# A change to a kernel

A Trainium2 kernel in raw Bass. Each change is traced through the code before it is run; then its result is given, and at the end why.

## The inputs

From the reference program:

~~~python
kernel_name = 'mk_vit_tower_cls_d2_tok_img1024_r4_6027a5'
~~~

The reference program's inputs, by name, type and shape:

~~~text
x: float32 [16, 64, 256, 4]
cls_tok: float32 [1, 1, 256]
L0_tok_Wq_w: float32 [64, 64]
L0_tok_Wq_b: float32 [64]
L0_tok_Wk_w: float32 [64, 64]
L0_tok_Wk_b: float32 [64]
L0_tok_Wv_w: float32 [64, 64]
L0_tok_Wv_b: float32 [64]
L0_tok_w_bias: float32 [256, 256]
L0_tok_out_w: float32 [256, 256]
L0_tok_out_b: float32 [256]
L0_tok_ln_g: float32 [256]
L0_tok_ln_b: float32 [256]
L0_tok_local_mask: bool [256, 256]
L0_attn_W_k: float32 [256, 256]
L0_attn_W_v: float32 [256, 256]
L0_attn_W_q: float32 [256, 256]
L0_ffn_gate_w: float32 [8, 256]
L0_ffn_gate_b: float32 [8]
L0_ffn_w1: float32 [8, 256, 1024]
L0_ffn_b1: float32 [8, 1024]
L0_ffn_w3: float32 [8, 256, 1024]
L0_ffn_b3: float32 [8, 1024]
L0_ffn_w2: float32 [8, 512, 256]
L0_ffn_b2: float32 [8, 256]
L0_ffn_sw1: float32 [256, 1024]
L0_ffn_sb1: float32 [1024]
L0_ffn_sw3: float32 [256, 1024]
L0_ffn_sb3: float32 [1024]
L0_ffn_sw2: float32 [512, 256]
L0_ffn_sb2: float32 [256]
L1_attn_W_Q: float32 [256, 256]
L1_attn_W_K: float32 [256, 256]
L1_attn_W_V: float32 [256, 256]
L1_attn_W_O: float32 [256, 256]
L1_ffn_w_gate: float32 [1024, 256]
L1_ffn_w_up: float32 [1024, 256]
L1_ffn_w_down: float32 [256, 1024]
~~~

## The kernel

This version passes the check below. Parts that the changes do not touch are left out, as marked.

~~~python
from contextlib import ExitStack
import concourse.bass as bass
from concourse import mybir
P = 128
D = 256
NB = 16
L = 256
C = 64
HT = 4
NT = 2 * NB + 2
CLS = 2 * NB
EPS = 1e-5
E = 8
I = 512
MT = 256
# ... lines 16 to 19 left out
MAGIC = 1.5 * 2 ** 23
# ... lines 21 to 27 left out
AX = mybir.AxisListType
LAST = "E"
class Steps:
    def __init__(self, engine, sem, per):
        self.engine, self.sem, self.per, self.base, self.k = engine, sem, per, 0, 0
    def round(self, n):
        assert self.k in (0, self.per), (self.k, self.per)
        self.base, self.k = n * self.per, 0
    def then_wait(self, instruction, passed=None):
        instruction.then_inc(self.sem, 1)
        self.k += 1
        value = self.base + self.k
        if passed:
            if not isinstance(value, int):
                value = self.engine.to_reg(value)
            self.engine.wait_ge(*passed)
        self.engine.wait_ge(self.sem, value)
class Memory:
    def __init__(self, nc, stack, prefix):
        self.nc, self.stack, self.prefix = nc, stack, prefix
    def sb(self, name, shape, dt=F32):
        return self.stack.enter_context(self.nc.sbuf_tensor(self.prefix + name, shape, dt))
    def ps(self, name, shape, dt=F32):
        return self.stack.enter_context(self.nc.psum_tensor(self.prefix + name, shape, dt))
    def sem(self, name):
        return self.nc.alloc_semaphore(self.prefix + name)
# ... lines 54 to 58 left out
def tokenizer(nc, H, args):
    with ExitStack() as stack:
# ... lines 61 to 79 left out
        stats = m.sb("stats", [P, 2, 6])
        mv = m.sb("mv", [P, 2, 2])
        rstd = m.sb("rstd", [P, 2])
# ... lines 83 to 88 left out
        ps_h = m.ps("ps_h", [P, 2, D])
# ... lines 90 to 106 left out
        var_done = m.sem("var_done")
# ... lines 108 to 167 left out
        def _(pe):
            pe.wait_ge(weights_in, 7 * 16)
            def project(i, b, first):
                n = 2 * i + b
                pe.wait_ge(xa_in[b], 16 * i + 16)
                if not first:
                    pe.wait_ge(exps_done, n)
                    pe.wait_ge(mix_done, n)
                for s in range(2):
                    for h in range(HT):
                        last = nc.tensor.matmul(ps_qkv[:, s, h, 0:3 * C], xa[b][:, h, s * P:(s + 1) * P],
                                                wqkv[:, :], start=True, stop=True)
                last.then_inc(qkv_done, 1)
# ... lines 181 to 246 left out
        def _(dve):
# ... lines 248 to 261 left out
            def gate(i, b):
                n = 2 * i + b
                y_chain.round(n)
                dve.wait_ge(nd_done, n + 1)
                y_chain.then_wait(nc.vector.scalar_tensor_tensor(
                    den[:, :, :], eq[b][:, :, :], 1.0, ps_nd[:, :, 1, :], ALU.add, ALU.mult))
                y_chain.then_wait(nc.vector.reciprocal(rec[:, :, :], den[:, :, :]))
                nc.vector.tensor_tensor(y[:, :, :], ps_nd[:, :, 0, :], rec[:, :, :], ALU.mult).then_inc(y_done, 1)
# ... lines 270 to 298 left out
def recurrence(nc, H, xs, args):
    NBLK, BW = 32, 8
    U = 2 * NBLK + 1
    GROUPS = [(0, 33), (33, U)]
    with ExitStack() as stack:
# ... lines 304 to 308 left out
        half = m.sb("half", [P, U])
        stats = m.sb("stats", [P, 2, 6])
        mv = m.sb("mv", [P, 2, 2])
        rstd = m.sb("rstd", [P, 2])
        xn = m.sb("xn", [P, 2, D])
# ... lines 314 to 322 left out
        T = m.sb("T", [P, U, BW, BW])
# ... lines 324 to 326 left out
        th = [m.sb(f"th{b}", [P, U, BW]) for b in range(2)]
# ... lines 328 to 345 left out
        var_done = m.sem("var_done")
# ... lines 347 to 386 left out
        def _(pool):
            for b in range(2):
                pool.sem_inc(out_done[b], 1)
            nc.gpsimd.memset(mhalf[:, :], -0.5).then_inc(consts, 1)
            nc.gpsimd.memset(eps[:, :], EPS).then_inc(consts, 1)
            nc.gpsimd.memset(half[:, :], 0.5).then_inc(consts, 1)
# ... lines 393 to 399 left out
            rstd_steps = Steps(pool, m.sem("pool_rstd"), 1)
            out_steps = Steps(pool, m.sem("pool_out"), 4)
            def root(k):
                rstd_steps.round(k)
                pool.wait_ge(var_done, k + 1)
                rstd_steps.then_wait(nc.gpsimd.tensor_tensor(rstd[:, :], mv[:, :, 1], eps[:, :], ALU.add))
                nc.gpsimd.tensor_tensor(rstd[:, :], rstd[:, :], mhalf[:, :], ALU.pow).then_inc(rstd_done, 1)
            def norm(n):
                pool.wait_ge(ss_done, n + 1)
                nc.gpsimd.tensor_tensor(nrm[:, :], ss[:, :], half[:, :], ALU.pow).then_inc(nrm_done, 1)
            def gate(i, b):
                n = 2 * i + b
                out_steps.round(n)
                pool.wait_ge(gate_done, n + 1)
                out_steps.then_wait(nc.gpsimd.tensor_tensor(o[:, :, :], th[b][:, :, :], sqh[b][:, :, :], ALU.mult))
                out_steps.then_wait(nc.gpsimd.tensor_tensor(o[:, :, :], o[:, :, :], sqh[b][:, :, :], ALU.add))
                out_steps.then_wait(nc.gpsimd.tensor_tensor(o[:, :, :], o[:, :, :], sq[b][:, :, :], ALU.mult))
                tiles = H[:, bass.ds(2 * n, 2), :]
                out_steps.then_wait(nc.gpsimd.tensor_tensor(
                    tiles, tiles, o[:, 0:U - 1, :].rearrange("p (s u) j -> p s (u j)", s=2), ALU.add))
                nc.gpsimd.tensor_copy(ocls[:, bass.ds(n, 1), :], o[0:NBLK, U - 1:U, :]).then_inc(out_done[b], 1)
                pool.wait_ge(out_done[b], i + 2)
# ... lines 422 to 436 left out
        def _(pe):
            pe.wait_ge(ident_done, 1)
            pe.wait_ge(weights_in, 16)
            def project(k):
                pe.wait_ge(xn_done, k + 1)
                for c in range(2):
                    for s in range(2):
                        last = nc.tensor.transpose(ps_xT[:, c, s * P:(s + 1) * P],
                                                   xn[:, s, c * P:(c + 1) * P], ident[:, :])
                last.then_inc(xT_done, 1)
                pe.wait_ge(xT_copied, k + 1)
                pe.wait_ge(kvq_copied, k)
                for s in range(2):
                    for j in range(3):
                        for c in range(2):
                            last = nc.tensor.matmul(ps_kvq[:, s, j, :], xT[:, c, s * P:(s + 1) * P],
                                                    w[:, c, j * D:(j + 1) * D], start=c == 0, stop=c == 1)
                last.then_inc(kvq_done, 1)
# ... lines 455 to 459 left out
        def _(act):
            def copy_xT(k):
                act.wait_ge(xT_done, k + 1)
                nc.scalar.activation(xT[:, :, :], ps_xT[:, :, :], ACT.Copy).then_inc(xT_copied, 1)
# ... lines 464 to 470 left out
            def squash(n, g):
                lo, hi = GROUPS[g]
                act.wait_ge(pre_done[g], n + 1)
                nc.scalar.activation(S[:, lo:hi], S[:, lo:hi], ACT.Tanh).then_inc(tanh_done[g], 1)
            def gate(i, b):
                n = 2 * i + b
                act.wait_ge(sq_done, n + 1)
                act.wait_ge(out_done[b], i + 1)
                nc.scalar.activation(th[b][:, :, :], sq[b][:, :, :], ACT.Tanh, scale=0.5)
                nc.scalar.activation(sqh[b][:, :, :], sq[b][:, :, :], ACT.Copy, scale=0.5).then_inc(gate_done, 1)
            copy_xT(0)
            act.wait_ge(kvq_done, 1)
            nc.scalar.activation(row[:, :].rearrange("p (c d) -> p c d", c=3), ps_kvq[0:1, 0, 0:3, :],
                                 ACT.Copy).then_inc(row_copied, 1)
            act.wait_ge(row_copied, 1)
            act.sem_inc(kvq_copied, 1)
# ... lines 487 to 505 left out
        def _(dve):
            stat_steps = Steps(dve, m.sem("dve_stat"), 1)
            ksq_steps = Steps(dve, m.sem("dve_ksq"), 1)
            kn_steps = Steps(dve, m.sem("dve_kn"), 3)
            pre_steps = [Steps(dve, m.sem(f"dve_pre{g}"), 4) for g in range(2)]
            post_steps = [Steps(dve, m.sem(f"dve_post{g}"), 1) for g in range(2)]
            def normalise(k, tiles):
# ... lines 513 to 515 left out
                stat_steps.then_wait(last, (state_zero, 1))
                for s in range(2):
                    last = nc.vector.bn_aggr(mv[:, s, :], stats[:, s, :])
                last.then_inc(var_done, 1)
# ... lines 520 to 525 left out
            def sums(n, b):
# ... lines 527 to 529 left out
                ksq_steps.then_wait(nc.vector.tensor_tensor(ksq[:, :, :], k, k, ALU.mult))
                nc.vector.tensor_reduce(ss[:, :], ksq[:, :, :], axis=AX.X, op=ALU.add).then_inc(ss_done, 1)
            def unit(n, b):
                kn_steps.round(n)
                dve.wait_ge(nrm_done, n + 1)
                kn_steps.then_wait(nc.vector.tensor_scalar(nrm[:, :], nrm[:, :], 1e-6, None, ALU.add))
                kn_steps.then_wait(nc.vector.reciprocal(rn[:, :], nrm[:, :]))
                kn_steps.then_wait(nc.vector.tensor_tensor(kn[b][:, :, :], kvq[b][:, 0], over(rn[:, :], 2, BW),
                                                           ALU.mult))
            def pre(n, b, g):
# ... lines 540 to 544 left out
                steps.then_wait(nc.vector.tensor_tensor(t, s, over(k, 2, BW), ALU.mult))
                steps.then_wait(nc.vector.tensor_reduce(got[:, lo:hi], t, axis=AX.X, op=ALU.add))
                steps.then_wait(nc.vector.tensor_tensor(delta[:, lo:hi], kvq[b][:, 1, lo:hi], got[:, lo:hi],
                                                        ALU.subtract))
                steps.then_wait(nc.vector.tensor_tensor(t, over(delta[:, lo:hi], 3, BW), over(k, 2, BW), ALU.mult))
                nc.vector.tensor_tensor(s, s, t, ALU.add).then_inc(pre_done[g], 1)
            def post(i, b, g):
# ... lines 552 to 556 left out
                post_steps[g].then_wait(nc.vector.tensor_tensor(t, S[:, lo:hi], over(kvq[b][:, 2, lo:hi], 2, BW),
# ... lines 558 to 593 left out
def route(nc, H, xn, place, share, whose, shared_w, args):
    with ExitStack() as stack:
# ... lines 596 to 608 left out
        stats = m.sb("stats", [P, 2, 6])
        mv = m.sb("mv", [P, 2, 2])
        rstd = m.sb("rstd", [P, 2])
# ... lines 612 to 635 left out
        var_done = m.sem("var_done")
# ... lines 637 to 660 left out
        def _(pool):
# ... lines 662 to 669 left out
            steps = Steps(pool, m.sem("pool_rstd"), 1)
            with pool.Fori(0, PAIRS) as k:
                steps.round(k)
                pool.wait_ge(var_done, k + 1)
                steps.then_wait(nc.gpsimd.tensor_tensor(rstd[:, :], mv[:, :, 1], eps[:, :], ALU.add))
                nc.gpsimd.tensor_tensor(rstd[:, :], rstd[:, :], mhalf[:, :], ALU.pow).then_inc(rstd_done, 1)
# ... lines 676 to 698 left out
        def _(act):
            with act.Fori(0, PAIRS) as k:
# ... lines 701 to 703 left out
                nc.scalar.activation(xT[:, :, :], ps_xT[:, :, :], ACT.Copy).then_inc(xT_copied, 1)
# ... lines 705 to 707 left out
        def _(dve):
            stat_steps = Steps(dve, m.sem("dve_stat"), 1)
            dve.sem_inc(lg_copied, 1)
            dve.wait_ge(consts_in, 6 * 16)
            with dve.Fori(0, PAIRS) as k:
# ... lines 713 to 715 left out
                stat_steps.then_wait(last, (consts_in, 6 * 16))
                for s in range(2):
                    last = nc.vector.bn_aggr(mv[:, s, :], stats[:, s, :])
                last.then_inc(var_done, 1)
# ... lines 720 to 725 left out
                nc.vector.tensor_copy(logits[:, bass.ds(2 * k, 2), :], ps_lg[:, :, :]).then_inc(lg_copied, 1)
            one = Steps(dve, m.sem("dve_route"), 100)
            dve.wait_ge(lg_copied, PAIRS + 1)
            go = one.then_wait
# ... lines 730 to 781 left out
def experts(nc, H, xn, xs, ys, place, share, whose, shared_w, args):
# ... lines 783 to 794 left out
        for half in range(2):
# ... lines 796 to 821 left out
    with ExitStack() as stack:
# ... lines 823 to 834 left out
        th = m.sb("th", [P, MT])
        gate = m.sb("gate", [P, MT])
# ... lines 837 to 845 left out
        w_in = [m.sem(f"w_in{u}") for u in range(2)]
# ... lines 847 to 852 left out
        half_gate = m.sem("half_gate")
        th_done = m.sem("th_done")
# ... lines 855 to 864 left out
        def _(sp):
            sp.dma_start(b2[2][:, :], args["experts_b2"][E:E + 1, :].broadcast_to([P, D])).then_inc(shared_b2_in, 16)
            def load(before, t, after):
# ... lines 868 to 876 left out
                sp.dma_start(wt[t.w][:, :], args["experts"][bass.ds(e, 1)].rearrange("o p n -> (o p) n"))\
                    .then_inc(w_in[t.w], 16)
                if not first:
                    sp.wait_ge(y_copied, t.n - t.gap + 2)
                sp.dma_start(b2[t.w][:, :], args["experts_b2"][bass.ds(e, 1), :].broadcast_to([P, D]))\
                    .then_inc(w_in[t.w], 16)
# ... lines 883 to 885 left out
        def _(pool):
# ... lines 887 to 891 left out
            for t in range(TOKEN_TILES):
                n = P if t < CLS else NB
                for k in range(2):
                    pool.indirect_dma_start(
                        out=xs, out_offset=bass.IndirectOffsetOnAxis(ap=place[k][0:n, t, :], axis=0),
                        in_=xn[0:n, t, :], in_offset=None).then_inc(rows_out, 16)
# ... lines 898 to 909 left out
        def _(pe):
            def turn(t):
                if t.shared:
                    pe.wait_ge(x_taken, t.i + 1)
                else:
                    pe.wait_ge(x_in[t.b], 16 * t.g + 16)
                for c in range(2):
                    for s in range(2):
                        last = nc.tensor.transpose(ps_xT[:, c, s * P:(s + 1) * P],
                                                   xrow[t.b][:, s, c * P:(c + 1) * P], ident[:, :])
                last.then_inc(xT_done, 1)
            def up(t, h, first):
                if h == 0:
                    if not t.shared:
                        pe.wait_ge(w_in[t.w], 32 * t.g + 32)
                    pe.wait_ge(xT_copied, t.n + 1)
                if not first:
                    pe.wait_ge(half_gate, 4 * t.n + h - 1)
                for w in range(2):
                    for k in range(2):
                        for c in range(2):
                            last = nc.tensor.matmul(ps_up[h % 2][:, w, k, :],
                                                    w13[t.w][:, c, w, k, h * P:(h + 1) * P], xT[t.b][:, c, :],
                                                    start=c == 0, stop=c == 1)
                last.then_inc(up_done, 1)
            def down(t):
                pe.wait_ge(h_done, 4 * t.n + 4)
                pe.wait_ge(y_copied, t.n + 1)
                for s in range(2):
                    for h in range(CH):
                        last = nc.tensor.matmul(ps_y[:, s, :], hT[t.b][:, h, s * P:(s + 1) * P], w2[t.w][:, h, :],
                                                start=h == 0, stop=h == CH - 1)
                last.then_inc(down_done, 1)
# ... lines 943 to 956 left out
        def _(act):
            def copy(t):
                act.wait_ge(xT_done, t.n + 1)
                nc.scalar.activation(xT[t.b][:, :, :], ps_xT[:, :, :], ACT.Copy).then_inc(xT_copied, 1)
            def chunk(t, h, first):
                q = 4 * t.n + h
                act.wait_ge(up_done, q + 1)
                if not first:
                    act.wait_ge(half_gate, q)
                for k in range(2):
                    last = nc.scalar.activation(x3[:, k, :], ps_up[h % 2][:, 1, k, :], ACT.Identity,
                                                bias=b13[t.w][:, h, 1, k:k + 1])
                last.then_inc(x3_done, 1)
                act.wait_ge(half_gate, q + 1)
                nc.scalar.activation(th[:, :], glc[:, 0, :], ACT.Tanh, scale=1.702).then_inc(th_done, 1)
# ... lines 972 to 975 left out
            def take(t):
                nc.scalar.activation(xrow[t.b][:, :, :], xn[:, bass.ds(2 * t.i, 2), :], ACT.Copy).then_inc(x_taken, 1)
# ... lines 978 to 986 left out
            for b in range(2):
                act.sem_inc(y_out[b], 16)
# ... lines 989 to 992 left out
        def _(dve):
            head_steps = Steps(dve, m.sem("dve_head"), 1)
            tail_steps = Steps(dve, m.sem("dve_tail"), 1)
            shared_added = m.sem("shared_added")
            routed_added = m.sem("routed_added")
            dve.sem_inc(y_copied, 1)
            dve.wait_ge(shared_b2_in, 16)
            def chunk(t, h):
# ... lines 1001 to 1007 left out
                head_steps.then_wait(last)
                nc.vector.tensor_scalar(glc[:, 0, :], gl[:, 0, :], 7.0, 0.5, ALU.min, ALU.mult)
                nc.vector.tensor_scalar(glc[:, 1, :], gl[:, 1, :], -7.0, 7.0, ALU.max, ALU.min)\
                    .then_inc(half_gate, 1)
                dve.wait_ge(th_done, q + 1)
                tail_steps.then_wait(nc.vector.scalar_tensor_tensor(gate[:, :], th[:, :], 1.0, glc[:, 0, :],
# ... lines 1014 to 1053 left out
def queries_keys_values(nc, H, qkv, class_keys, vcls, args):
    G = AH // 4
    with ExitStack() as stack:
# ... lines 1057 to 1063 left out
        stats = m.sb("stats", [P, 2, 6])
        mv = m.sb("mv", [P, 2, 2])
        rstd = m.sb("rstd", [P, 2])
# ... lines 1067 to 1078 left out
        var_done = m.sem("var_done")
# ... lines 1080 to 1094 left out
        def _(sp):
# ... lines 1096 to 1099 left out
            sp.dma_start(vcls, qkv[0:NB, CLS, 2 * D:3 * D]).then_inc(vcls_out, 16)
            sp.wait_ge(vcls_out, 16)
        @block.gpsimd
        def _(pool):
            pool.sem_inc(added, 1)
# ... lines 1105 to 1112 left out
            steps = Steps(pool, m.sem("pool_rstd"), 1)
            def root(k):
                steps.round(k)
                pool.wait_ge(var_done, k + 1)
                steps.then_wait(nc.gpsimd.tensor_tensor(rstd[:, :], mv[:, :, 1], eps[:, :], ALU.add))
                nc.gpsimd.tensor_tensor(rstd[:, :], rstd[:, :], mhalf[:, :], ALU.pow).then_inc(rstd_done, 1)
# ... lines 1119 to 1149 left out
        def _(act):
            act.sem_inc(v_copied, 1)
            with act.Fori(0, PAIRS) as k:
                act.wait_ge(xT_done, k + 1)
                nc.scalar.activation(xT[:, :, :], ps_xT[:, :, :], ACT.Copy).then_inc(xT_copied, 1)
# ... lines 1155 to 1161 left out
            nc.scalar.activation(kpad[:, :, 0:DH], ps_p[:, 0, 1, :].rearrange("p (h j) -> p h j", h=AH),
                                 ACT.Copy).then_inc(kpad_done, 1)
# ... lines 1164 to 1170 left out
        def _(dve):
            stat_steps = Steps(dve, m.sem("dve_stat"), 1)
            dve.sem_inc(turned, 1)
            dve.wait_ge(consts_in, 3 * 16)
            def normalise(k):
# ... lines 1176 to 1178 left out
                stat_steps.then_wait(last, (consts_in, 3 * 16))
                for s in range(2):
                    last = nc.vector.bn_aggr(mv[:, s, :], stats[:, s, :])
                last.then_inc(var_done, 1)
# ... lines 1183 to 1204 left out
def attention(nc, qkv, class_keys, vcls, args):
    G = AH // 4
    R = AH // 2
    QK = 0.25
    with ExitStack() as stack:
# ... lines 1210 to 1253 left out
        def _(sp):
            sp.dma_start(vc[:, :], vcls[0:1, :].broadcast_to([P, D])).then_inc(vc_in, 16)
            with sp.Fori(1, NB) as n:
                sp.wait_ge(o_read, n + 1)
                sp.dma_start(vc[:, :], vcls[bass.ds(n, 1), :].broadcast_to([P, D])).then_inc(vc_in, 16)
# ... lines 1259 to 1276 left out
        def _(pe):
            pe.wait_ge(ident16_done, 1)
            pe.sem_inc(pv_done, 1)
# ... lines 1280 to 1294 left out
            def turn(n, r):
                pe.wait_ge(exp_done, R * n + r + 2)
                pe.wait_ge(pT_copied, R * n + r + 1)
                for hh in range(2):
                    for c in range(3):
                        last = nc.tensor.transpose(ps_t[:, hh, c * P:(c + 1) * P],
                                                   pr[r % 2][:, hh, c * P:(c + 1) * P], ident[:, :])
                last.then_inc(pT_done, 1)
# ... lines 1303 to 1339 left out
        def _(act):
            act.wait_ge(zeroed, 4)
            act.sem_inc(exp_done, 1)
            def pads(n):
                act.wait_ge(turned, n)
                for s in range(2):
                    last = nc.scalar.activation(
                        pad[:, s, :, :, 0:DH].rearrange("p a h j -> p (a h) j"),
                        qkv[:, bass.ds(2 * n + s, 1), 0:2 * D].rearrange("p o (h j) -> p (o h) j", j=DH),
                        ACT.Copy)
                last.then_inc(padded, 1)
            def sequence(n):
                act.wait_ge(turned, n + 1)
                nc.scalar.activation(qkT[:, 0].rearrange("p g s t -> p (g s t)"),
                                     ps_s[0][:, :, :].rearrange("p a b -> p (a b)"), ACT.Copy).then_inc(q_copied, 1)
                for r in range(R):
# ... lines 1356 to 1358 left out
                    for hh in range(2):
                        h = 2 * r + hh
                        nc.scalar.activation(pr[r % 2][:, hh, 0:P], ps_s[r % 2][:, hh, 0:P], ACT.Exp,
                                             bias=nmx[:, h, 0:1], scale=QK)
                        last = nc.scalar.activation(pr[r % 2][:, hh, P:3 * P], ps_s[r % 2][:, hh, P:3 * P], ACT.Exp,
                                                    bias=nmx[:, h, 1:2], scale=QK)
                    last.then_inc(exp_done, 1)
                act.wait_ge(sc_less, n + 1)
                nc.scalar.activation(pc[:, :, :], pc[:, :, :], ACT.Exp, scale=QK).then_inc(pc_done, 1)
            pads(0)
            with act.Fori(0, NB - 1) as n:
# ... lines 1370 to 1373 left out
        def _(dve):
            mx_steps = Steps(dve, m.sem("dve_mx"), 2)
            out_steps = Steps(dve, m.sem("dve_out"), 1)
            dve.sem_inc(pT_copied, 1)
            dve.sem_inc(o_read, 1)
            def maxima(n, r):
                mx_steps.round(R * n + r)
                dve.wait_ge(s_done, R * n + r + 1)
                two = slice(2 * r, 2 * r + 2)
                nc.vector.tensor_reduce(mx[:, two, 0], ps_s[r % 2][:, :, 0:P], axis=AX.X, op=ALU.max)
                mx_steps.then_wait(nc.vector.tensor_reduce(mx[:, two, 1], ps_s[r % 2][:, :, P:3 * P],
                                                           axis=AX.X, op=ALU.max))
                mx_steps.then_wait(nc.vector.tensor_tensor(mx[:, two, :], mx[:, two, :],
# ... lines 1387 to 1393 left out
            with dve.Fori(0, NB) as n:
# ... lines 1395 to 1401 left out
                for r in range(R):
                    if r + 1 < R:
                        maxima(n, r + 1)
                    else:
                        dve.wait_ge(nmx_done, R * n + R)
                        nc.vector.tensor_tensor(pc[:, :, :], sc[:, :, :], mx[:, :, :].rearrange("p h q -> p q h"),
                                                ALU.subtract).then_inc(sc_less, 1)
                    copy_pT(n, r)
                out_steps.round(n)
# ... lines 1411 to 1414 left out
                    nc.vector.tensor_tensor(o[:, q], over(pc[:, q, :], 2, DH),
                                            vc[:, :].rearrange("p (h j) -> p h j", h=AH), ALU.mult)
                out_steps.then_wait(nc.vector.tensor_tensor(den[:, :, :], ps_v[:, :, :, DH], pc[:, :, :], ALU.add))
                nc.vector.reciprocal(den[:, :, :], den[:, :, :])
                for q in range(2):
                    last = nc.vector.tensor_tensor(o[:, q], o[:, q], ps_v[:, q, :, 0:DH], ALU.add)
                last.then_inc(o_read, 1)
                dve.wait_ge(o_read, n + 2)
                for q in range(2):
                    last = nc.vector.tensor_tensor(
                        qkv[:, bass.ds(2 * n + q, 1), 0:D].rearrange("p o (h j) -> p (o h) j", h=AH), o[:, q],
                        over(den[:, q, :], 2, DH), ALU.mult)
                last.then_inc(o_done, 1)
# ... lines 1428 to 1433 stand in the diff
        ident16 = m.sb("ident16", [P, P], BF16)
        ones = m.sb("ones", [P, P])
        mhalf = m.sb("mhalf", [P, 1])
        eps = m.sb("eps", [P, 1])
        wo = m.sb("wo", [P, 2, D])
        wf = m.sb("wf", [P, 2, 2 * F])
        wdf = m.sb("wdf", [P, FC, D])
        wq = m.sb("wq", [P, 2, 2 * F], BF16)
        wdq = m.sb("wdq", [P, FC, D], BF16)
# ... lines 1443 to 1452 stand in the diff
        xn = m.sb("xn", [P, D])
        xr = m.sb("xr", [P, D])
        xq = m.sb("xq", [P, D], BF16)
# ... lines 1456 to 1475 stand in the diff
        ps_h = m.ps("ps_h", [P, D])
        ps_d = m.ps("ps_d", [P, D])
        ps_zqT = m.ps("ps_zqT", [P, FC, P], BF16)
        w_in = m.sem("w_in")
        consts = m.sem("consts")
        ident_done = m.sem("ident_done")
        sums_done = m.sem("sums_done")
        total_done = m.sem("total_done")
        wq_done = m.sem("wq_done")
        ao_copied = m.sem("ao_copied")
        aoT_done = m.sem("aoT_done")
        aoT_copied = m.sem("aoT_copied")
        h_done = m.sem("h_done")
        var_done = m.sem("var_done")
        rstd_done = m.sem("rstd_done")
        xq_done = m.sem("xq_done")
# ... lines 1492 to 1498 stand in the diff
        zqT_done = m.sem("zqT_done")
        zqT_copied = m.sem("zqT_copied")
# ... lines 1501 to 1506 stand in the diff
            sp.dma_start(wf[:, :, :], args["ffn_gu"].rearrange("(c p) n -> p c n", p=P)).then_inc(w_in, 16)
            sp.dma_start(wdf[:, :, :], args["ffn_down"].rearrange("(c p) n -> p c n", p=P)).then_inc(w_in, 16)
            sp.dma_start(wo[:, :, :], args["att_wo"].rearrange("(c p) n -> p c n", p=P)).then_inc(w_in, 16)
            for b in range(2):
                sp.sem_inc(stored[b], 16)
            with sp.Fori(0, NB) as i:
                for b in range(2):
                    sp.wait_ge(res_done, 2 * i + b + 1)
                    sp.dma_start(out[bass.ds(i, 1), 1 + b * P:1 + (b + 1) * P, :].rearrange("o p d -> (o p) d"),
                                 res[b][:, :]).then_inc(stored[b], 16)
            sp.wait_ge(res_done, 2 * NB + 1)
            sp.dma_start(out[:, 0, :], res[0][0:NB, :]).then_inc(stored[0], 16)
            sp.wait_ge(stored[0], 16 * (NB + 2))
            sp.wait_ge(stored[1], 16 * (NB + 1))
        @block.gpsimd
        def _(pool):
            nc.gpsimd.memset(mhalf[:, :], -0.5).then_inc(consts, 1)
            nc.gpsimd.memset(eps[:, :], EPS).then_inc(consts, 1)
            nc.gpsimd.memset(ones[:, :], 1.0).then_inc(consts, 1)
            nc.gpsimd.memset(ident[:, :], 0.0).then_inc(consts, 1)
            pool.wait_ge(consts, 4)
            nc.gpsimd.affine_select(out=ident[:, :], in_=ident[:, :], compare_op=ALU.not_equal, fill=1.0,
                                    base=0, pattern=[[-1, P]], channel_multiplier=1).then_inc(ident_done, 1)
# ... lines 1530 to 1540 stand in the diff
            pe.wait_ge(sums_done, 1)
            nc.tensor.matmul(ps_aoT[:, 0, 0:3], ones[:, :], sums[:, :], start=True, stop=True).then_inc(total_done, 1)
# ... lines 1543 to 1568 stand in the diff
                for c in range(FC):
                    last = nc.tensor.transpose(ps_zqT[:, c, :], zq[:, c * P:(c + 1) * P], ident16[:, :])
                last.then_inc(zqT_done, 1)
                pe.wait_ge(zqT_copied, t + 1)
# ... lines 1573 to 1623 stand in the diff
            setup = Steps(dve, m.sem("dve_setup"), 100)
            go = setup.then_wait
            dve.wait_ge(w_in, 3 * 16)
            parts = [wf[:, :, 0:F], wf[:, :, F:2 * F], wdf[:, :, :]]
            rounded = [wq[:, :, 0:F], wq[:, :, F:2 * F], wdq[:, :, :]]
            for k, part in enumerate(parts):
                last = v.tensor_reduce(sums[:, k:k + 1], part, axis=AX.XY, op=ALU.add, apply_absolute_value=True)
            last.then_inc(sums_done, 1)
            dve.wait_ge(total_done, 1)
# ... lines 1633 to 1640 stand in the diff
            for k, part in enumerate(parts):
                last = v.tensor_scalar(part, part, MAGIC - 1, MAGIC + 1, ALU.max, ALU.min)
            go(last)
# ... lines 1644 to 1699 stand in the diff
        block = stack.enter_context(nc.Block())
        @block.sync
        def _(sp):
            for s in range(2):
                sp.dma_start(out[:, 1 + s * P:1 + (s + 1) * P, :].rearrange("n p d -> p n d"),
                             H[:, s:2 * NB:2, :]).then_inc(stored, 16)
            sp.dma_start(out[:, 0, :], H[0:NB, CLS, :]).then_inc(stored, 16)
            sp.wait_ge(stored, 48)
def build(nc, args, out):
    with ExitStack() as stack:
        H = stack.enter_context(nc.sbuf_tensor("H", [P, NT, D], F32))
        xs = nc.dram_tensor("xs_dram", (ROUTED * MT, D), F32).ap()
        ys = nc.dram_tensor("ys_dram", (ROUTED * MT, D), F32).ap()
        vcls = nc.dram_tensor("vcls_dram", (NB, D), F32).ap()
        with nc.cleanup_on_exit():
            tokenizer(nc, H, args)
            recurrence(nc, H, xs, args)
        with nc.cleanup_on_exit(), ExitStack() as moe:
# ... lines 1718 to 1720 left out
            xn = moe.enter_context(nc.sbuf_tensor("xn", [P, NT, D], F32))
            shared_w = moe.enter_context(nc.sbuf_tensor("shared_w", [P, EXPERT_COLS], F32))
            route(nc, H, xn, place, share, whose, shared_w, args)
            experts(nc, H, xn, xs, ys, place, share, whose, shared_w, args)
        if LAST == "C":
            store(nc, H, out)
            return
        with ExitStack() as att:
            qkv = att.enter_context(nc.sbuf_tensor("qkv", [P, NT, 3 * D], F32))
            class_keys = att.enter_context(nc.sbuf_tensor("class_keys", [P, AH // 4, 4, NB], F32))
            queries_keys_values(nc, H, qkv, class_keys, vcls, args)
            attention(nc, qkv, class_keys, vcls, args)
            bitlinear_ffn(nc, H, qkv, args, out)
def expert_rows(np, a):
    def up(w, sw):
        w = np.concatenate([w, sw[None]])
        return w.reshape(E + 1, 2, P, I, 2).transpose(0, 2, 1, 4, 3)
    def bias(b, sb):
        b = np.concatenate([b, sb[None]])
        return b.reshape(E + 1, I // P, P, 2).transpose(0, 2, 1, 3)
    w13 = np.stack([up(a["L0_ffn_w1"], a["L0_ffn_sw1"]), up(a["L0_ffn_w3"], a["L0_ffn_sw3"])], axis=3)
    w2 = np.concatenate([a["L0_ffn_w2"], a["L0_ffn_sw2"][None]]).reshape(E + 1, I // P, P, D).transpose(0, 2, 1, 3)
    b13 = np.stack([bias(a["L0_ffn_b1"], a["L0_ffn_sb1"]), bias(a["L0_ffn_b3"], a["L0_ffn_sb3"])], axis=3)
    return np.concatenate([w13.reshape(E + 1, P, -1), w2.reshape(E + 1, P, -1), b13.reshape(E + 1, P, -1)], axis=2)
def kernel(**inputs):
# ... lines 1746 to 1752 left out
    laid = {
        "tok_x": np.concatenate([x.transpose(0, 1, 3, 2).reshape(NB, C, HT * L),
                                 np.ones((NB, 1, HT * L), np.float32)], axis=1),
        "tok_xr": x.transpose(0, 2, 3, 1).reshape(NB, L, D),
        "tok_wqkv": np.concatenate([
            np.concatenate([a[f"L0_tok_W{c}_w"].T for c in "qkv"], axis=1),
            np.concatenate([a[f"L0_tok_W{c}_b"] for c in "qkv"])[None]], axis=0),
        "tok_wbT": a["L0_tok_w_bias"].T,
        "tok_maskT": a["L0_tok_local_mask"].T,
# ... lines 1762 to 1764 left out
        "att_w": np.concatenate([a[f"L1_attn_W_{c}"].T for c in "QKV"], axis=1),
        "att_wo": a["L1_attn_W_O"].T,
        "ffn_gu": np.concatenate([a["L1_ffn_w_gate"].T, a["L1_ffn_w_up"].T], axis=1),
        "ffn_down": a["L1_ffn_w_down"].T,
        "rope_cos": np.concatenate([np.cos(angle), np.cos(angle)], axis=1),
        "rope_sin": np.concatenate([-np.sin(angle), np.sin(angle)], axis=1),
        "gate_wT": a["L0_ffn_gate_w"].T, "gate_b": a["L0_ffn_gate_b"],
# ... lines 1772 to 1774 left out
        "is_token": np.concatenate([np.ones((P, CLS), np.float32), (np.arange(P)[:, None] < NB).astype(np.float32),
                                    np.zeros((P, 1), np.float32)], axis=1),
        "tile_no": np.arange(ROUTED, dtype=np.float32),
        "rec_w": np.concatenate([a[f"L0_attn_W_{c}"].T for c in "kvq"], axis=1),
# ... lines 1779 to 1788 left out
~~~

## The check

Each version is built for the chip and then run in the instruction-level simulator with its race detector on. The run must end, and the outputs must be finite and agree with the reference within bounds. A version can fail by a data race, a semaphore race, a deadlock, NaN or inf, wrong values, a read of memory that it has not written, or a refusal by the build. The simulator fills memory that was never written with NaN and refuses most reads of bytes that still belong to an earlier tile.

## Change 1, to the kernel above

~~~diff
--- before.py
+++ after.py
@@ -1428,6 +1428,8 @@
 def bitlinear_ffn(nc, H, att, args, out):
     F = 1024
     FC = F // P
+    HALF = F // 2
+    T = CLS + 1
     with ExitStack() as stack:
         m = Memory(nc, stack, "ff_")
         ident = m.sb("ident", [P, P])
@@ -1443,10 +1445,8 @@
         sums = m.sb("sums", [P, 3])
         wscale = m.sb("wscale", [P, 3])
         winv = m.sb("winv", [P, 3])
-        winv2 = m.sb("winv2", [P, 2])
         ao = [m.sb(f"ao{b}", [P, D]) for b in range(2)]
         aoT = m.sb("aoT", [P, 2, P])
-        h = [m.sb(f"h{b}", [P, D]) for b in range(2)]
         stats = m.sb("stats", [P, 6])
         mv = m.sb("mv", [P, 2])
         rstd = m.sb("rstd", [P, 1])
@@ -1456,20 +1456,18 @@
         xqT = m.sb("xqT", [P, 2, P], BF16)
         amax = m.sb("amax", [P, 1])
         ascale = m.sb("ascale", [P, 1])
-        ainv = m.sb("ainv", [P, 1])
-        half_gate = [m.sb(f"half_gate{b}", [P, 1]) for b in range(2)]
-        prod = [m.sb(f"prod{b}", [P, 1]) for b in range(2)]
-        th = m.sb("th", [P, F])
-        z = m.sb("z", [P, F])
-        zr = m.sb("zr", [P, F])
+        gate_scale = [m.sb(f"gate_scale{b}", [P, 1]) for b in range(2)]
+        up_scale = [m.sb(f"up_scale{b}", [P, 1]) for b in range(2)]
+        silu = m.sb("silu", [P, F])
+        z = [m.sb(f"z{b}", [P, F]) for b in range(2)]
         zq = m.sb("zq", [P, F], BF16)
         zqT = m.sb("zqT", [P, FC, P], BF16)
         zmax = m.sb("zmax", [P, 1])
         zscale = m.sb("zscale", [P, 1])
         zmul = m.sb("zmul", [P, 1])
-        down_scale = m.sb("down_scale", [P, 1])
+        down_scale = [m.sb(f"down_scale{b}", [P, 1]) for b in range(2)]
         res = [m.sb(f"res{b}", [P, D]) for b in range(2)]
-        ps_gu = m.ps("ps_gu", [P, 2, F])
+        ps_gu = m.ps("ps_gu", [P, 2, 2, HALF])
         ps_tr = m.ps("ps_tr", [P, 4, P])
         ps_aoT = ps_tr[:, 0:2, :]
         ps_xqT = ps_tr[:, 2, :].bitcast(BF16).rearrange("p (c t) -> p c t", c=2)
@@ -1492,7 +1490,7 @@
         xqT_done = m.sem("xqT_done")
         xqT_copied = m.sem("xqT_copied")
         gu_done = m.sem("gu_done")
-        th_done = m.sem("th_done")
+        silu_done = m.sem("silu_done")
         gu_read = m.sem("gu_read")
         zr_done = m.sem("zr_done")
         zq_done = m.sem("zq_done")
@@ -1501,6 +1499,16 @@
         down_done = m.sem("down_done")
         res_done = m.sem("res_done")
         stored = [m.sem(f"stored{b}") for b in range(2)]
+        def exists(t):
+            return not isinstance(t, int) or 0 <= t < T
+        def all_turns(engine, turn):
+            turn(0, 0)
+            pairs = (T - 4) // 2
+            with engine.Fori(0, pairs) as i:
+                turn(2 * i + 1, 1)
+                turn(2 * i + 2, 0)
+            for t in range(2 * pairs + 1, T + 1):
+                turn(t, t % 2)
         block = stack.enter_context(nc.Block())
         @block.sync
         def _(sp):
@@ -1530,11 +1538,25 @@
             pool.wait_ge(ident_done, 1)
             nc.gpsimd.tensor_copy(ident16[:, :], ident[:, :]).then_inc(ident_done, 1)
             steps = Steps(pool, m.sem("pool_rstd"), 1)
-            with pool.Fori(0, CLS + 1) as t:
+            def take(t, b):
+                if not isinstance(t, int) or t >= 2:
+                    pool.wait_ge(aoT_done, t - 1)
+                nc.gpsimd.tensor_copy(ao[b][:, :], att[:, bass.ds(t, 1), 0:D]).then_inc(ao_copied, 1)
+            def root(t):
                 steps.round(t)
                 pool.wait_ge(var_done, t + 1)
                 steps.then_wait(nc.gpsimd.tensor_tensor(rstd[:, :], mv[:, 1:2], eps[:, :], ALU.add))
                 nc.gpsimd.tensor_tensor(rstd[:, :], rstd[:, :], mhalf[:, :], ALU.pow).then_inc(rstd_done, 1)
+            def turn(t, b):
+                if exists(t + 3):
+                    take(t + 3, 1 - b)
+                if exists(t + 2):
+                    root(t + 2)
+            for t in range(3):
+                take(t, t % 2)
+            for t in range(2):
+                root(t)
+            all_turns(pool, turn)
         @block.tensor
         def _(pe):
             pe.wait_ge(consts, 4)
@@ -1543,26 +1565,32 @@
             pe.wait_ge(wq_done, 1)
             pe.wait_ge(ident_done, 2)
             pe.wait_ge(w_in, 3 * 16)
-            def front(t, b):
+            def turn_ao(t, b):
                 pe.wait_ge(ao_copied, t + 1)
                 for c in range(2):
                     last = nc.tensor.transpose(ps_aoT[:, c, :], ao[b][:, c * P:(c + 1) * P], ident[:, :])
                 last.then_inc(aoT_done, 1)
+            def project(t):
                 pe.wait_ge(aoT_copied, t + 1)
                 for c in range(2):
                     last = nc.tensor.matmul(ps_h[:, :], aoT[:, c, :], wo[:, c, :], start=c == 0, stop=c == 1)
                 last.then_inc(h_done, 1)
+            def turn_x(t):
                 pe.wait_ge(xq_done, t + 1)
+                pe.wait_ge(aoT_copied, t + 3 if exists(t + 2) else T)
                 for c in range(2):
                     last = nc.tensor.transpose(ps_xqT[:, c, :], xq[:, c * P:(c + 1) * P], ident16[:, :])
                 last.then_inc(xqT_done, 1)
-            def up(t):
-                pe.wait_ge(xqT_copied, t + 1)
-                pe.wait_ge(gu_read, t + 1)
-                for j in range(4):
+            def up(t, half):
+                if half == 0:
+                    pe.wait_ge(xqT_copied, t + 1)
+                if not isinstance(t, int) or t > 0:
+                    pe.wait_ge(gu_read, 2 * t - 1 + half)
+                for k in range(2):
                     for c in range(2):
-                        last = nc.tensor.matmul(ps_gu[:, j // 2, (j % 2) * 512:(j % 2) * 512 + 512], xqT[:, c, :],
-                                                wq[:, c, j * 512:(j + 1) * 512], start=c == 0, stop=c == 1)
+                        cols = slice(k * F + half * HALF, k * F + (half + 1) * HALF)
+                        last = nc.tensor.matmul(ps_gu[:, half, k, :], xqT[:, c, :], wq[:, c, cols],
+                                                start=c == 0, stop=c == 1)
                 last.then_inc(gu_done, 1)
             def down(t):
                 pe.wait_ge(zq_done, t + 1)
@@ -1573,51 +1601,66 @@
                 for c in range(FC):
                     last = nc.tensor.matmul(ps_d[:, :], zqT[:, c, :], wdq[:, c, :], start=c == 0, stop=c == FC - 1)
                 last.then_inc(down_done, 1)
-            front(0, 0)
-            with pe.Fori(0, NB) as i:
-                for b in range(2):
-                    t = 2 * i + b
-                    up(t)
-                    front(t + 1, 1 - b)
-                    down(t)
-            up(CLS)
-            down(CLS)
+            def turn(t, b):
+                if exists(t + 1):
+                    turn_x(t + 1)
+                if exists(t - 1):
+                    if not exists(t + 1):
+                        pe.wait_ge(res_done, t - 1)
+                    down(t - 1)
+                if exists(t + 1):
+                    up(t + 1, 0)
+                    up(t + 1, 1)
+                if exists(t + 2):
+                    project(t + 2)
+                if exists(t + 3):
+                    turn_ao(t + 3, 1 - b)
+            turn_ao(0, 0)
+            project(0)
+            turn_ao(1, 1)
+            pe.wait_ge(var_done, 1)
+            project(1)
+            turn_ao(2, 0)
+            turn_x(0)
+            up(0, 0)
+            up(0, 1)
+            all_turns(pe, turn)
         @block.scalar
         def _(act):
-            def take(t, b):
-                act.wait_ge(aoT_done, t)
-                nc.scalar.activation(ao[b][:, :], att[:, bass.ds(t, 1), 0:D], ACT.Copy).then_inc(ao_copied, 1)
-            def front(t):
+            def copy_ao(t):
                 act.wait_ge(aoT_done, t + 1)
                 nc.scalar.activation(aoT[:, :, :], ps_aoT, ACT.Copy).then_inc(aoT_copied, 1)
             def copy_x(t):
                 act.wait_ge(xqT_done, t + 1)
                 nc.scalar.activation(xqT[:, :, :], ps_xqT, ACT.Copy).then_inc(xqT_copied, 1)
-            def squash(t, b):
-                act.wait_ge(gu_done, t + 1)
-                act.wait_ge(gu_read, t + 1)
-                nc.scalar.activation(th[:, :], ps_gu[:, 0, :], ACT.Tanh, scale=half_gate[b][:, :]).then_inc(th_done, 1)
-            def down(t):
+            def gate(t, b, half):
+                act.wait_ge(gu_done, 2 * t + half + 1)
+                nc.scalar.activation(silu[:, half * HALF:(half + 1) * HALF], ps_gu[:, half, 0, :], ACT.Silu,
+                                     scale=gate_scale[b][:, :]).then_inc(silu_done, 1)
+            def round_z(t, b):
                 act.wait_ge(zr_done, t + 1)
-                nc.scalar.activation(zq[:, :], zr[:, :], ACT.Copy, bias=-MAGIC).then_inc(zq_done, 1)
+                nc.scalar.activation(zq[:, :], z[b][:, :], ACT.Copy, bias=-MAGIC).then_inc(zq_done, 1)
             def copy_z(t):
                 act.wait_ge(zqT_done, t + 1)
                 nc.scalar.activation(zqT[:, :, :], ps_zqT[:, :, :], ACT.Copy).then_inc(zqT_copied, 1)
-            take(0, 0)
-            front(0)
+            def turn(t, b):
+                if exists(t + 1):
+                    copy_x(t + 1)
+                if exists(t - 1):
+                    copy_z(t - 1)
+                if exists(t + 1):
+                    gate(t + 1, 1 - b, 0)
+                    gate(t + 1, 1 - b, 1)
+                if exists(t + 3):
+                    copy_ao(t + 3)
+                if exists(t):
+                    round_z(t, b)
+            for t in range(3):
+                copy_ao(t)
             copy_x(0)
-            with act.Fori(0, NB) as i:
-                for b in range(2):
-                    t = 2 * i + b
-                    take(t + 1, 1 - b)
-                    squash(t, b)
-                    front(t + 1)
-                    down(t)
-                    copy_x(t + 1)
-                    copy_z(t)
-            squash(CLS, 0)
-            down(CLS)
-            copy_z(CLS)
+            gate(0, 0, 0)
+            gate(0, 0, 1)
+            all_turns(act, turn)
         @block.vector
         def _(dve):
             v = nc.vector
@@ -1633,8 +1676,6 @@
             go(v.tensor_scalar(winv[:, :], ps_aoT[:, 0, 0:3], 1.0 / (F * D), 1e-5, ALU.mult, ALU.max))
             go(v.reciprocal(wscale[:, :], winv[:, :]))
             go(v.reciprocal(winv[:, :], wscale[:, :]))
-            v.tensor_scalar(winv2[:, 0:1], winv[:, 0:1], 0.5, None, ALU.mult)
-            go(v.tensor_scalar(winv2[:, 1:2], winv[:, 0:1], winv[:, 1:2], 0.5, ALU.mult, ALU.mult))
             for k, part in enumerate(parts):
                 last = v.tensor_scalar(part, part, wscale[:, k:k + 1], MAGIC, ALU.mult, ALU.add)
             go(last)
@@ -1644,56 +1685,69 @@
             for k, part in enumerate(parts):
                 last = v.tensor_scalar(rounded[k], part, MAGIC, None, ALU.subtract)
             last.then_inc(wq_done, 1)
-            front_steps = Steps(dve, m.sem("dve_front"), 9)
-            up_steps = Steps(dve, m.sem("dve_up"), 7)
-            dve.sem_inc(gu_read, 1)
-            def front(t, b):
-                front_steps.round(t)
-                go = front_steps.then_wait
+            add_steps = Steps(dve, m.sem("dve_add"), 2)
+            round_steps = Steps(dve, m.sem("dve_round"), 6)
+            z_steps = Steps(dve, m.sem("dve_z"), 7)
+            def add_projection(t):
+                add_steps.round(t)
+                go = add_steps.then_wait
+                h = H[:, bass.ds(t, 1), :]
                 dve.wait_ge(h_done, t + 1)
-                go(v.tensor_tensor(h[b][:, :], ps_h[:, :], H[:, bass.ds(t, 1), :], ALU.add))
-                go(v.bn_stats(stats[:, :], h[b][:, :]), (w_in, 3 * 16))
+                go(v.tensor_tensor(h, ps_h[:, :], h, ALU.add))
+                go(v.bn_stats(stats[:, :], h), (w_in, 3 * 16))
                 v.bn_aggr(mv[:, :], stats[:, :]).then_inc(var_done, 1)
+            def round_x(t, b):
+                round_steps.round(t)
+                go = round_steps.then_wait
                 dve.wait_ge(rstd_done, t + 1)
-                go(v.tensor_scalar(xn[:, :], h[b][:, :], mv[:, 0:1], rstd[:, :], ALU.subtract, ALU.mult))
+                go(v.tensor_scalar(xn[:, :], H[:, bass.ds(t, 1), :], mv[:, 0:1], rstd[:, :],
+                                   ALU.subtract, ALU.mult))
                 go(v.tensor_reduce(amax[:, :], xn[:, :], axis=AX.X, op=ALU.max, apply_absolute_value=True))
                 go(v.tensor_scalar(amax[:, :], amax[:, :], 1e-5, 1.0 / 127.0, ALU.max, ALU.mult))
                 go(v.reciprocal(ascale[:, :], amax[:, :]))
                 go(v.tensor_scalar(xr[:, :], xn[:, :], ascale[:, :], MAGIC, ALU.mult, ALU.add))
+                v.tensor_scalar(gate_scale[b][:, :], amax[:, :], winv[:, 0:1], None, ALU.mult)
+                v.tensor_scalar(up_scale[b][:, :], amax[:, :], winv[:, 1:2], None, ALU.mult)
                 go(v.tensor_scalar(xr[:, :], xr[:, :], MAGIC - 128, MAGIC + 127, ALU.max, ALU.min))
-                v.tensor_scalar(half_gate[b][:, :], amax[:, :], winv2[:, 0:1], None, ALU.mult)
+                if not isinstance(t, int) or t > 0:
+                    dve.wait_ge(xqT_done, t)
                 v.tensor_scalar(xq[:, :], xr[:, :], MAGIC, None, ALU.subtract).then_inc(xq_done, 1)
-                go(v.tensor_scalar(prod[b][:, :], amax[:, :], amax[:, :], winv2[:, 1:2], ALU.mult, ALU.mult))
-            def up(t, b):
-                up_steps.round(t)
-                go = up_steps.then_wait
-                dve.wait_ge(th_done, t + 1)
-                go(v.scalar_tensor_tensor(z[:, :], th[:, :], 1.0, ps_gu[:, 0, :], ALU.add, ALU.mult))
-                v.tensor_tensor(z[:, :], z[:, :], ps_gu[:, 1, :], ALU.mult).then_inc(gu_read, 1)
-                dve.wait_ge(gu_read, t + 2)
-                go(v.tensor_reduce(zmax[:, :], z[:, :], axis=AX.X, op=ALU.max, apply_absolute_value=True))
-                go(v.tensor_scalar(zmax[:, :], zmax[:, :], prod[b][:, :], 1e-5, ALU.mult, ALU.max))
+            def multiply(t, b):
+                z_steps.round(t)
+                go = z_steps.then_wait
+                for half in range(2):
+                    cols = slice(half * HALF, (half + 1) * HALF)
+                    dve.wait_ge(silu_done, 2 * t + half + 1)
+                    v.tensor_tensor(z[b][:, cols], silu[:, cols], ps_gu[:, half, 1, :], ALU.mult)\
+                        .then_inc(gu_read, 1)
+                dve.wait_ge(gu_read, 2 * t + 2)
+                go(v.tensor_reduce(zmax[:, :], z[b][:, :], axis=AX.X, op=ALU.max, apply_absolute_value=True))
+                go(v.tensor_scalar(zmax[:, :], zmax[:, :], up_scale[b][:, :], 1e-5, ALU.mult, ALU.max))
                 go(v.tensor_scalar(zmax[:, :], zmax[:, :], 1.0 / 127.0, None, ALU.mult))
                 go(v.reciprocal(zscale[:, :], zmax[:, :]))
-                v.tensor_scalar(down_scale[:, :], zmax[:, :], winv[:, 2:3], None, ALU.mult)
-                go(v.tensor_scalar(zmul[:, :], zscale[:, :], prod[b][:, :], None, ALU.mult))
-                go(v.tensor_scalar(zr[:, :], z[:, :], zmul[:, :], MAGIC, ALU.mult, ALU.add))
-                v.tensor_scalar(zr[:, :], zr[:, :], MAGIC - 128, MAGIC + 127, ALU.max, ALU.min).then_inc(zr_done, 1)
-            def final(i, b):
-                t = 2 * i + b
+                go(v.tensor_scalar(zmul[:, :], zscale[:, :], up_scale[b][:, :], None, ALU.mult))
+                go(v.tensor_scalar(z[b][:, :], z[b][:, :], zmul[:, :], MAGIC, ALU.mult, ALU.add))
+                v.tensor_scalar(z[b][:, :], z[b][:, :], MAGIC - 128, MAGIC + 127, ALU.max, ALU.min)\
+                    .then_inc(zr_done, 1)
+                go(v.tensor_scalar(down_scale[b][:, :], zmax[:, :], winv[:, 2:3], None, ALU.mult))
+            def finish(t, b):
                 dve.wait_ge(down_done, t + 1)
-                dve.wait_ge(stored[b], 16 * i + 16)
-                v.scalar_tensor_tensor(res[b][:, :], ps_d[:, :], down_scale[:, :], h[b][:, :],
+                dve.wait_ge(stored[b], 16 * (t // 2 + 1) if isinstance(t, int) else 8 * (t - b) + 16)
+                v.scalar_tensor_tensor(res[b][:, :], ps_d[:, :], down_scale[b][:, :], H[:, bass.ds(t, 1), :],
                                        ALU.mult, ALU.add).then_inc(res_done, 1)
-            front(0, 0)
-            with dve.Fori(0, NB) as i:
-                for b in range(2):
-                    t = 2 * i + b
-                    up(t, b)
-                    front(t + 1, 1 - b)
-                    final(i, b)
-            up(CLS, 0)
-            final(NB, 0)
+            def turn(t, b):
+                if exists(t + 1):
+                    round_x(t + 1, 1 - b)
+                if exists(t):
+                    multiply(t, b)
+                if exists(t + 2):
+                    add_projection(t + 2)
+                if exists(t - 1):
+                    finish(t - 1, 1 - b)
+            add_projection(0)
+            round_x(0, 0)
+            add_projection(1)
+            all_turns(dve, turn)
 def store(nc, H, out):
     with ExitStack() as stack:
         stored = nc.alloc_semaphore("dump_stored")
~~~

### Trace

1. Hunks, in order.
- Constants `HALF` = 512 and `T = CLS + 1` = 33 are added.
- `winv2`, `h`, `ainv`, `half_gate`, `prod`, `th`, `zr` go. `gate_scale`, `up_scale`, `silu`, and doubled `z` and `down_scale` come. `ps_gu` becomes [P, 2, 2, 512].
- `th_done` is replaced by `silu_done`. `exists` and `all_turns` are added.
- Pool takes over the `ao` copies and runs `root` ahead.
- PE is split into `turn_ao`, `project`, `turn_x`, `up(t, half)` and `down`, with new waits on `aoT_copied`, `gu_read`, `res_done` and `var_done`.
- ACT has `copy_ao`, `copy_x`, `gate`, `round_z`, `copy_z`.
- DVE drops two setup operations and the initial `gu_read` increment. It has `add_projection` (in place in `H`), `round_x`, `multiply` and `finish`.

2. Space. Removed: `h` 2 KiB, `th` 4 KiB, `zr` 4 KiB. Added: `silu` 4 KiB and one more `z`, 4 KiB. SBUF shrinks by about 2 KiB. `ps_gu` stays 8 KiB. Each [half, k] is 512 fp32, one bank, so every `up` matmul stays in a single bank.

3. Loop cover. `pairs = (33 - 4) // 2` = 14. Turn 0 runs first, then the loop gives turns 1 to 28 and the tail gives 29 to 33. In the loop `exists` is always True; its largest index is 28 + 3 = 31 < 33, so no index leaves the range. Parities: `turn(2i+1, 1)` and `turn(2i+2, 0)` agree with t % 2.

4. Step counters. `add_steps` has two `go` calls for per = 2. `round_steps` has xn, amax reduce, amax scale, reciprocal, xr, clamp: 6 for 6. `z_steps` has reduce, scale, 1/127, reciprocal, zmul, z, down_scale: 7 for 7. The assertion in `round` holds.

5. Prologue, Pool. `take(0)`, `take(1)` write `ao[0]`, `ao[1]`. `take(2)` waits `aoT_done` ≥ 1, so the PE has finished reading `ao[0]`. `root(0)` waits `var_done` ≥ 1, `root(1)` waits 2. `rstd` is overwritten by `root(1)` only after DVE's `round_x(0)`, because `add_projection(1)` follows it on DVE. These close.

6. Prologue, PE. `turn_ao(0)` brings `aoT_done` = 1; ACT's `copy_ao(0)` brings `aoT_copied` = 1; `project(0)` passes and `h_done` = 1. `turn_ao(1)` comes next; can `copy_ao(1)` overwrite `aoT` under `project(0)`? It waits `aoT_done` ≥ 2, posted by a later PE instruction, and the Trainium skill's TensorE page states that matmuls complete in program order, so no. `project(1)` waits `var_done` ≥ 1, so DVE has read `ps_h`, and `aoT_copied` ≥ 2. `turn_ao(2)` brings `aoT_done` = 3 and ACT brings `aoT_copied` = 3.

7. `turn_x(0)` waits `xq_done` ≥ 1 and `pe.wait_ge(aoT_copied, t + 3 if exists(t + 2) else T)`. With t = 0 that is 3. Three transposes have been issued, so it passes, and the shared bank of `ps_tr` is free of ACT's read when the PE writes it. `up(0, 0)` and `up(0, 1)` need only `xqT_copied` ≥ 1, which `copy_x(0)` gives. `gu_done` reaches 2 and both `gate(0, 0, half)` run.

8. Turn 0 on PE: `if exists(t + 1): turn_x(t + 1)` comes first, so `turn_x(1)`. It waits `xq_done` ≥ 2: DVE's `round_x(1)` has `rstd_done` = 2 and `xqT_done` ≥ 1, so it arrives. Next comes the `aoT_copied` wait with t = 1: `exists(3)` is True, so the value is 4. Who brings the fourth increment? Only `copy_ao` increments it: ACT's prologue does `for t in range(3): copy_ao(t)`, giving 3, and the fourth is `copy_ao(3)` in ACT's turn 0.

9. `copy_ao(3)` waits `aoT_done` ≥ 4. Its fourth increment comes from `turn_ao(3)`, which is `if exists(t + 3): turn_ao(t + 3, 1 - b)`, the last call of PE turn 0. The PE stands at the wait in `turn_x(1)`, in front of it. A second edge leads the same way: ACT's turn 0 begins with `copy_x(1)`, waiting `xqT_done` ≥ 2, which the blocked `turn_x(1)` would post. Precedence was checked: the expression is `(t + 3) if exists(t + 2) else T`. In general `turn_x(t)` for t ≥ 1 follows transposes 0 to t + 1 only, so the counter can be at most t + 2 there. The value t + 3 fits the prologue's `turn_x(0)` alone. The cycle is real on every schedule.

10. Could another engine free it? Pool: `take(3)` waits `aoT_done` ≥ 2 and passes, then `root(2)` waits `var_done` ≥ 3. DVE: `multiply(0)` finishes, then `add_projection(2)` waits `h_done` ≥ 3, posted by `project(2)` later in PE turn 0. SP waits `res_done` ≥ 1, posted by `finish(0)` in DVE turn 1. None increments `aoT_copied`; all stop.

11. Is there a race before the stall? `multiply(0)` half 0 reads bank [0, 1] after `silu_done` ≥ 1, while ACT may read [1, 0]: different banks. `up(0, 1)` writes the half-1 banks while ACT reads half 0. `gate_scale[0]` is written before `xq` on DVE and reaches ACT through `xq_done`, PE and `gu_done`. `xq` is rewritten in `round_x(1)` only after `xqT_done` ≥ 1. `multiply(0)` waits `gu_read` ≥ 2 before the reduce. `ps_h` and `ps_d`, even in one bank, meet no concurrent access, since no `down` is reached.

12. Build questions: `v.bn_stats(stats[:, :], h)` now takes a [P, 1, D] view where the old operand was [P, D], and `ACT.Silu` is new here. The skill lists Silu among the activation functions. It does not say that a size-1 middle dimension is refused, and the old code already mixed such an `H` slice with 2-D operands. A small risk of a refusal remains.

13. Weighing: the certain fault is the PE waiting in turn 0 for `aoT_copied` ≥ 4 ahead of its own `turn_ao(3)`. No race or wrong value was found earlier in time. The forecast is that the run stops there with every engine waiting.

Verdict before the run: it deadlocks (chance of passing: 3 in 100).

### Result

The version deadlocked.

~~~text
DeadlockException: Deadlock detected!
simulate(): machine quiescent with 18 timeline(s) still parked — deadlock:
  core 0 I-7323: parked on SemWait { wait: SyncWait { sync_type: semaphore, id: 152, ant_name: Some("ff_var_done"), wait_mode: sem_ge_imm, wait_value: Some(3), wait_reg: None }, receive_overhead_ns: 35 }
  core 0 I-7414: parked on SemWait { wait: SyncWait { sync_type: semaphore, id: 150, ant_name: Some("ff_aoT_copied"), wait_mode: sem_ge_imm, wait_value: Some(4), wait_reg: None }, receive_overhead_ns: 29 }
  core 0 I-7701: parked on SemWait { wait: SyncWait { sync_type: semaphore, id: 155, ant_name: Some("ff_xqT_done"), wait_mode: sem_ge_imm, wait_value: Some(2), wait_reg: None }, receive_overhead_ns: 8 }
[cut]
~~~

## Trying a fix

Steps 8 and 9 found it: I-7414 is the PE parked at `ff_aoT_copied` 4, I-7701 ACT's `copy_x(1)` at `ff_xqT_done` 2. A repair needs `t + 2` in the turns, capped at `T`, and still 3 before `turn_x(0)`, whose bank ACT may be reading.

~~~diff
--- before.py
+++ after.py
@@ -1578,5 +1578,5 @@
             def turn_x(t):
                 pe.wait_ge(xq_done, t + 1)
-                pe.wait_ge(aoT_copied, t + 3 if exists(t + 2) else T)
+                pe.wait_ge(aoT_copied, t + 2 if exists(t + 1) else T)
                 for c in range(2):
                     last = nc.tensor.transpose(ps_xqT[:, c, :], xq[:, c * P:(c + 1) * P], ident16[:, :])
@@ -1622,4 +1622,5 @@
             project(1)
             turn_ao(2, 0)
+            pe.wait_ge(aoT_copied, 3)
             turn_x(0)
             up(0, 0)
~~~

Before `turn_x(t)` in a turn the PE has issued transposes 0 to t + 1, so t + 2 copies are reachable and also cover every earlier read of `ps_aoT`. The tail asks 33 at t = 31 and t = 32, the total. The prologue keeps 3. Later waits, recounted through turn 33, close, including `res_done` 31 and 32. The remaining risk is a race or wrong value in turns the stalled run never reached. Chance of passing: 88 in 100.

The patched version passed the check.

The run confirms that both lines together let every turn end with values within bounds; neither line was run alone, and the patched version was not run on a chip. It cures the fault, since it awaits only copies whose transposes the PE has already issued. The forecast's "transposes 0 to t + 1" goes one too far at t = 32, where the last is 32 and the cap `T` = 33 applies.

## Why change 1 failed

The deciding rule is that a queue blocks behind its own wait: a wait may count only increments whose causes do not stand behind it on the same engine. It is read from the code's order, and the message bears it out.

Before the change no such wait was needed. `front` ran one tile at a time, and its own wait for the copy of `ps_aoT` preceded the transposes into `ps_xqT`. A chip would hang as well: the Trainium skill's page "Debugging Trainium Hangs" names unsatisfiable semaphore waits as a cause (not run).

The trace in hindsight. Steps 8 and 9 decided it, and both hold. Step 9's general bound of t + 2 became the patched version's value in the turns; at t = 32 the bound is `T`. The line had asked too much from t = 1 to t = 30; at t = 31 and t = 32 it already asked for `T`. The result settles step 12's doubt: the build accepted the [P, 1, D] operand of `bn_stats` and `ACT.Silu`. Step 11's absence of an earlier race agrees with the passing run.

To carry over. When a software pipeline is rebuilt with lookahead, count for each wait the increments that need nothing standing behind it on the waiting engine, directly or through other engines, in the prologue, in the first turn and in the tail. A value right for the prologue call can be one too high for the same helper inside a turn.
